# A change to a kernel

A Trainium2 kernel in raw Bass. Each change is traced through the code before it is run; then its result is given, and at the end why.

## The inputs

From the reference program:

~~~python
kernel_name = 'mk_adaln_d1_jaxref_r8_f73b33'
_drawn_inputs = setup_inputs
def setup_inputs(seed: int=0):
    np.random.seed(seed)
    _w = jnp.asarray
    def _L0_attn_setup():
        import jax, jax.numpy as jnp
        import numpy as np
        HEADS = 16
        DIM_HEAD = 128
        SCALE = 16.0
        EPS = 1e-05
        def _layernorm(x, g):
            mu = jnp.mean(x, axis=-1, keepdims=True)
            var = jnp.mean((x - mu) ** 2, axis=-1, keepdims=True)
            return (x - mu) * jax.lax.rsqrt(var + EPS) * g
        def _l2norm(t):
            return t * jax.lax.rsqrt(jnp.sum(t * t, axis=-1, keepdims=True) + 1e-12)
        key = jax.random.key(seed)
        ks = jax.random.split(key, 5)
        B, N, dim = (2, 256, 256)
        hidden = HEADS * DIM_HEAD
        x = jax.random.normal(ks[0], (B, N, dim), dtype=jnp.float32)
        g_norm = jnp.ones((dim,), dtype=jnp.float32)
        Wq = jax.random.normal(ks[1], (dim, hidden), dtype=jnp.float32) * dim ** (-0.5)
        Wkv = jax.random.normal(ks[2], (dim, 2 * DIM_HEAD), dtype=jnp.float32) * dim ** (-0.5)
        Wout = jax.random.normal(ks[3], (hidden, dim), dtype=jnp.float32) * hidden ** (-0.5)
        g_out = jnp.ones((dim,), dtype=jnp.float32)
        return {'x': x, 'g_norm': g_norm, 'Wq': Wq, 'Wkv': Wkv, 'Wout': Wout, 'g_out': g_out}
    _L0_attn_in = _L0_attn_setup()
    def _L0_ffn_setup():
        import jax, jax.numpy as jnp
        import numpy as np
        DIM = 256
        N_EXPERTS = 8
        TOP_K = 2
        key = jax.random.key(seed)
        ks = jax.random.split(key, 5)
        x = jax.random.normal(ks[0], (4, 512, DIM), dtype=jnp.float32)
        W_up = jax.random.normal(ks[1], (DIM, DIM), dtype=jnp.float32) * (1.0 / np.sqrt(DIM))
        W_down = jax.random.normal(ks[2], (DIM, DIM), dtype=jnp.float32) * (1.0 / np.sqrt(DIM))
        W_gate = jax.random.normal(ks[3], (N_EXPERTS, DIM), dtype=jnp.float32) * (1.0 / np.sqrt(DIM))
        W_expert = jax.random.normal(ks[4], (DIM, DIM), dtype=jnp.float32) * (1.0 / np.sqrt(DIM))
        return {'x': x, 'W_up': W_up, 'W_down': W_down, 'W_gate': W_gate, 'W_expert': W_expert}
    _L0_ffn_in = _L0_ffn_setup()
    _L0_c = _w((lambda *s: np.random.randn(*s).astype(np.float32) * 0.05)(16, 256))
    _L0_wmod = _w((lambda *s: np.random.randn(*s).astype(np.float32) * 0.05)(256, 6 * 256) * 256 ** (-0.5))
    _d = {'L0_attn_x': _L0_attn_in['x'], 'L0_attn_g_norm': _L0_attn_in['g_norm'], 'L0_attn_Wq': _L0_attn_in['Wq'], 'L0_attn_Wkv': _L0_attn_in['Wkv'], 'L0_attn_Wout': _L0_attn_in['Wout'], 'L0_attn_g_out': _L0_attn_in['g_out'], 'L0_ffn_W_up': _L0_ffn_in['W_up'], 'L0_ffn_W_down': _L0_ffn_in['W_down'], 'L0_ffn_W_gate': _L0_ffn_in['W_gate'], 'L0_ffn_W_expert': _L0_ffn_in['W_expert'], 'L0_c': _L0_c, 'L0_wmod': _L0_wmod}
    _x0 = _d['L0_attn_x']
    _d['L0_attn_x'] = jax.random.normal(jax.random.fold_in(jax.random.key(seed), 1), (16, 256, 256), dtype=_x0.dtype)
    del _x0
    return _d
def setup_inputs(seed=0):
    import zlib
    import numpy as np
    out = dict(_drawn_inputs(seed))
    spreads = {'L0_attn_g_norm': (1.0, 0.2), 'L0_attn_g_out': (1.0, 0.2)}
    factors = {}
    for name, (base, spread) in spreads.items():
        noise = np.random.default_rng([zlib.crc32(name.encode()), seed]).standard_normal(out[name].shape)
        drawn = base * np.exp(spread * noise) if base else spread * noise
        out[name] = jnp.asarray(drawn.astype(out[name].dtype))
    for name, factor in factors.items():
        out[name] = (out[name] * factor).astype(out[name].dtype)
    return out
~~~

## The kernel

This version passes the check below. Parts that the changes do not touch are left out, as marked.

~~~python
from contextlib import ExitStack
import concourse.bass as bass
from concourse import mybir
F32 = mybir.dt.float32
F32R = mybir.dt.float32r
ALU = mybir.AluOpType
ACT = mybir.ActivationFunctionType
B, N, D = 16, 256, 256
HEADS, DH = 16, 128
P = 128
DC = D // P
PAIRS = B // 2
TOK = 2 * N
KT = N // P
TILES = TOK // P
EXPERTS = 8
EG = D + EXPERTS
# ... lines 18 to 21 left out
NEWTON = 4
P_LN1 = 3 * TILES + NEWTON
# ... lines 24 to 28 left out
E_MOD = 8
MOD_FIX = 13
GATE = 4 + 5
def adaln_block(nc, x, g_norm_pc, wq, wkv, wo, g_out, wup_t, wdown_t, wgate_t, wexp, c_t, wmod, scratch, out):
    x_v = x.rearrange("(u b) (j p) d -> u p b j d", b=2, p=P)
    out_v = out.rearrange("(u b) (j p) d -> u p b j d", b=2, p=P)
    mod_v = scratch.rearrange("(u b) k d -> u b k d", b=2)
    with ExitStack() as ctx:
# ... lines 37 to 40 left out
        def sem(name):
            return ctx.enter_context(nc.semaphore(name))
        ps_q = psum("ps_q", [P, TOK])
        ps_s = psum("ps_s", [P, TOK])
        ps_sim = psum("ps_sim", [P, KT, TOK])
        ps_o = psum("ps_o", [P, TOK])
        ps_out = psum("ps_out", [P, TILES, D])
        ps_x = psum("ps_x", [P, TOK])
        wq_h, wq_l = sb("wq_h", [P, DC, HEADS * DH], F32R), sb("wq_l", [P, DC, HEADS * DH], F32R)
        wo_h, wo_l = sb("wo_h", [P, HEADS, D], F32R), sb("wo_l", [P, HEADS, D], F32R)
        wkv_h, wkv_l = sb("wkv_h", [P, DC, 2 * DH], F32R), sb("wkv_l", [P, DC, 2 * DH], F32R)
        wup_h, wup_l = sb("wup_h", [P, DC, D], F32R), sb("wup_l", [P, DC, D], F32R)
        wdn_h, wdn_l = sb("wdn_h", [P, DC, D], F32R), sb("wdn_l", [P, DC, D], F32R)
        weg_h, weg_l = sb("weg_h", [P, DC, EG], F32R), sb("weg_l", [P, DC, EG], F32R)
        ones = sb("ones", [P, P], F32R)
        ident = sb("ident", [P, P])
        gn = sb("gn", [P, DC])
        xn_h, xn_l = sb("xn_h", [P, DC, TOK], F32R), sb("xn_l", [P, DC, TOK], F32R)
        xc_h, xc_l = sb("xc_h", [P, DC, TOK], F32R), sb("xc_l", [P, DC, TOK], F32R)
        k_h, k_l = sb("k_h", [P, TOK], F32R), sb("k_l", [P, TOK], F32R)
        v_h, v_l = sb("v_h", [P, TILES, DH], F32R), sb("v_l", [P, TILES, DH], F32R)
        xin = sb("xin", [P, 2, KT, D])
        xin_flat = xin[:, :, :, :].rearrange("p b j d -> p (b j d)")
        ksq, kn = xin_flat[:, 0:TOK], xin_flat[:, TOK:2 * TOK]
        kr, vt = ksq, ksq
        ksq_h, ksq_l = sb("ksq_h", [P, TOK], F32R), sb("ksq_l", [P, TOK], F32R)
        mod_a = sb("mod_a", [P, 2, 2, D])
        late = sb("late", [P, 2, 2048])
        mod_b = late[:, 0, :].rearrange("p (b k d) -> p b k d", b=2, k=4)
        xres = late[:, 1, 0:1024].rearrange("p (b j d) -> p b j d", b=2, j=KT)
        ox = late[:, 1, 1024:2048].rearrange("p (b j d) -> p b j d", b=2, j=KT)
        ht_h, ht_l = sb("ht_h", [P, DC, TOK], F32R), sb("ht_l", [P, DC, TOK], F32R)
        rt_h, rt_l = sb("rt_h", [P, DC, TOK], F32R), sb("rt_l", [P, DC, TOK], F32R)
        ex = sb("ex", [P, TILES, EG])
# ... lines 75 to 82 left out
        ss = sb("ss", [P, TOK])
        ss_h, ss_l = sb("ss_h", [P, TOK], F32R), sb("ss_l", [P, TOK], F32R)
        o_work = sb("o_work", [P, 2, TOK])
        rden, on = o_work[:, 0, :], o_work[:, 1, :]
# ... lines 87 to 92 left out
        g_s, g_i, g_w = sb("g_s", [P, TILES]), sb("g_i", [P, TILES]), sb("g_w", [P, TILES])
        c_sb, c_e, c_s = sb("c_sb", [P, DC, B]), sb("c_e", [P, DC, B]), sb("c_s", [P, DC, B])
        gout16 = sq[0:B, 0:D]
        mod_rows = (pr[0:B, :, :].rearrange("b c (k d) -> b (c k) d", d=D),
                    q_work[0:B, 0, :].rearrange("b (k d) -> b k d", d=D))
        c_in, gn_in, gout_in = sem("c_in"), sem("gn_in"), sem("gout_in")
        wmod_in = [sem(f"wmod_in{n}") for n in range(3)]
        wkv_in, w2_in = sem("wkv_in"), sem("w2_in")
        stage_in = [sem("stage_in0"), sem("stage_in1")]
        xin_in, moda_in, xres_in, modb_in = sem("xin_in"), sem("moda_in"), sem("xres_in"), sem("modb_in")
        out_stored, mod_stored = sem("out_stored"), sem("mod_stored")
        const_zero, const_done, ones_done, eps_done = sem("const_zero"), sem("const_done"), sem("ones_done"), sem("eps_done")
        w_hi, w_lo = sem("w_hi"), sem("w_lo")
        wkv_hi, wkv_lo = sem("wkv_hi"), sem("wkv_lo")
        w2_hi, w2_lo = sem("w2_hi"), sem("w2_lo")
        c_exp, c_chain, mod_mm, mod_fix = sem("c_exp"), sem("c_chain"), sem("mod_mm"), sem("mod_fix")
        p_ln, p_mod, p_rs = sem("p_ln"), sem("p_mod"), sem("p_rs")
        xt_tr, xnh_done, xnl_done = sem("xt_tr"), sem("xnh_done"), sem("xnl_done")
        xch_done, xcl_done = sem("xch_done"), sem("xcl_done")
        kproj_done, ksq_done, ksqh_done, ksql_done = sem("kproj_done"), sem("ksq_done"), sem("ksqh_done"), sem("ksql_done")
        ksum_done, kln_done, rk_done, kn_done, kh_done, kl_done = sem("ksum_done"), sem("kln_done"), sem("rk_done"), sem("kn_done"), sem("kh_done"), sem("kl_done")
        vproj_done, vt_done, vtr_done, vh_done, vl_done = sem("vproj_done"), sem("vt_done"), sem("vtr_done"), sem("vh_done"), sem("vl_done")
        qproj_done, sq_done, sqh_done, sql_done = sem("qproj_done"), sem("sq_done"), sem("sqh_done"), sem("sql_done")
        qsum_done, qln_done, rq_done, qn_done, qh_done, ql_done = sem("qsum_done"), sem("qln_done"), sem("rq_done"), sem("qn_done"), sem("qh_done"), sem("ql_done")
        sim_done, exp_done, ph_done, pl_done = sem("sim_done"), sem("exp_done"), sem("ph_done"), sem("pl_done")
        ss_done, ssh_done, ssl_done, den_done = sem("ss_done"), sem("ssh_done"), sem("ssl_done"), sem("den_done")
        av_done, dln_done, rden_done, on_done, oh_done, ol_done = sem("av_done"), sem("dln_done"), sem("rden_done"), sem("on_done"), sem("oh_done"), sem("ol_done")
        out_done = sem("out_done")
        oxa_done, oxd_done, e_ln, e_mod, e_rs = sem("oxa_done"), sem("oxd_done"), sem("e_ln"), sem("e_mod"), sem("e_rs")
# ... lines 122 to 128 stand in the diff
            eng.wait_ge(s, value)
        class Step:
            def __init__(self, t, t16, h, first, last, past=False):
                self.t, self.t16, self.h, self.first, self.last, self.past = t, t16, h, first, last, past
            def n(self, d, per=1, k=None):
                k = per if k is None else k
# ... lines 135 to 140 left out
        def run(eng, step):
            for h in range(HEADS):
                step(Step(0, 0, h, True, False))
            with eng.Fori(1, PAIRS - 1) as t:
                t16 = t * HEADS
                for h in range(HEADS):
                    step(Step(t, t16, h, False, False))
            for h in range(HEADS):
# ... lines 149 to 154 stand in the diff
            def load_x(u):
                sp.wait_ge(kl_done, u)
                sp.wait_ge(vtr_done, u)
                sp.dma_start(xin[:, :, :, :], x_v[u]).then_inc(xin_in, 16)
                sp.dma_start(mod_a[:, :, :, :], mod_v[u, :, 0:2, :].partition_broadcast(P)).then_inc(moda_in, 16)
            def load_late(w):
                after(sp, e_mod, w * E_MOD)
                sp.dma_start(mod_b, mod_v[w, :, 2:6, :].partition_broadcast(P)).then_inc(modb_in, 16)
                sp.dma_start(xres, x_v[w]).then_inc(xres_in, 16)
            def store(w):
                sp.wait_ge(e_mod, w * E_MOD + E_MOD)
                sp.dma_start(out_v[w], ox).then_inc(out_stored, 16)
# ... lines 167 to 169 left out
            for n, place in enumerate((pr, q_work, o_work)):
                sp.dma_start(place[:, :, :], wmod_v[:, :, n * 512:(n + 1) * 512]).then_inc(wmod_in[n], 16)
            sp.dma_start(gout16, g_out.partition_broadcast(B)).then_inc(gout_in, 16)
            sp.dma_start(gn[:, :], g_norm_pc).then_inc(gn_in, 16)
            sp.dma_start(ss[:, :].rearrange("p (c n) -> p c n", c=DC),
                         wkv.rearrange("(c p) n -> p c n", p=P)).then_inc(wkv_in, 16)
            wq_v = wq.rearrange("(c p) n -> c p n", p=P)
# ... lines 177 to 197 stand in the diff
                load_late(t - 1)
                load_x(t + 1)
# ... lines 200 to 208 stand in the diff
                pe.matmul(o, wh, mh, start=start, stop=False, **kw)
                pe.matmul(o, wh, ml, start=False, stop=False, **kw)
                return pe.matmul(o, wl, mh, start=False, stop=stop, **kw)
            def project(o, wh, wl, cols, xh, xl):
                for c in range(DC):
                    last = mm3(o, wh[:, c, cols], wl[:, c, cols], xh[:, c, :], xl[:, c, :], c == 0, c == DC - 1)
                return last
# ... lines 216 to 218 left out
            def scores(s):
# ... lines 220 to 222 left out
                for c in range(KT):
                    after(pe, exp_done, s.n(-1, KT, c + 1))
                    for b in range(2):
                        kt = slice((b * KT + c) * P, (b * KT + c + 1) * P)
                        tok = slice(b * N, (b + 1) * N)
                        last = mm3(ps_sim[:, c, tok], k_h[:, kt], k_l[:, kt], q_h[:, tok], q_l[:, tok], True, True)
# ... lines 229 to 235 left out
            def attend(s):
# ... lines 237 to 241 left out
                for b in range(2):
                    tok = slice(b * N, (b + 1) * N)
                    for c in range(KT):
                        i = b * KT + c
                        last = mm3(ps_o[:, tok], v_h[:, i, :], v_l[:, i, :], pr_h[:, par, c, tok], pr_l[:, par, c, tok],
                                   c == 0, c == KT - 1)
                last.then_inc(av_done, 1)
            def softmax_sums(s):
                pe.wait_ge(ssl_done, s.n(-1))
                if s.has(1):
                    pe.wait_ge(qln_done, s.n(1))
                column_sums(ss_h[:, :], ss_l[:, :]).then_inc(den_done, 1)
# ... lines 254 to 260 left out
            def out_project(s):
                pe.wait_ge(ol_done, s.n(-2))
                if s.h == 2:
                    after(pe, oxa_done, s.t)
                    after(pe, oxd_done, s.t)
                    if s.first:
                        pe.wait_ge(w_lo, 4)
                h = (s.h - 2) % HEADS
                for j in range(TILES):
                    tile = slice(j * P, (j + 1) * P)
                    last = mm3(ps_out[:, j, :], o_h[:, tile], o_l[:, tile], wo_h[:, h, :], wo_l[:, h, :],
                               h == 0 and j % 2 == 0, h == HEADS - 1, skip_group_check=True)
                last.then_inc(out_done, 1)
# ... lines 274 to 287 stand in the diff
                project(ps_x[:, :], wkv_h, wkv_l, slice(0, DH), xn_h, xn_l).then_inc(kproj_done, 1)
            def k_norm(u, s):
                pe.wait_ge(ksql_done, u + 1)
                if s is not None:
# ... lines 292 to 335 stand in the diff
                else:
                    pe.wait_ge(f_done, w * TILES + KT)
# ... lines 338 to 344 stand in the diff
                h, t = s.h, s.t
                if not s.first:
# ... lines 347 to 398 left out
            for n, (place, bank) in enumerate(((pr, ps_sim[:, 0, :]), (q_work, ps_sim[:, 1, :]), (o_work, ps_o[:, :]))):
                pe.wait_ge(wmod_in[n], 16)
                for c in range(DC):
                    last = pe.matmul(bank[0:B, :], c_s[:, c, :], place[:, c, :], start=(c == 0), stop=(c == DC - 1))
                last.then_inc(mod_mm, 1)
            pe.wait_ge(const_done, 1)
            for c in range(DC):
# ... lines 406 to 426 stand in the diff
            h_transpose(w, 1)
            up(w, 0)
# ... lines 429 to 431 left out
            shared(w, 0, True)
            shared(w, 1, True)
        @block.scalar
        def _(act):
            def copy(o, i, **kw):
                return act.activation(o, i, ACT.Copy, **kw)
# ... lines 438 to 454 left out
            def q_rsqrt(s):
                act.wait_ge(qsum_done, s.n(1))
                after(act, qn_done, s.n(0))
                rsqrt(rq, ps_s[:, :], eps_q, qln_done, rq_done, s.n(1))
# ... lines 459 to 466 left out
            def squares(s):
                act.wait_ge(qproj_done, s.n(1))
                after(act, sql_done, s.n(0))
                act.activation(sq[:, :], ps_q[:, :], ACT.Square).then_inc(sq_done, 1)
                after(act, qsum_done, s.n(0))
                act.activation(sq_h[:, :], ps_q[:, :], ACT.Square).then_inc(sqh_done, 1)
            def xn_hi(u, c):
                act.wait_ge(xt_tr, u * DC + c + 1)
# ... lines 475 to 481 stand in the diff
                act.wait_ge(xnh_done, u * DC + DC)
                copy(xc_h[:, :, :], xn_h[:, :, :].bitcast(F32)).then_inc(xch_done, 1)
            def k_squares(u):
                act.wait_ge(kproj_done, u + 1)
                act.activation(ksq, ps_x[:, :], ACT.Square).then_inc(ksq_done, 1)
                act.activation(ksq_h[:, :], ps_x[:, :], ACT.Square).then_inc(ksqh_done, 1)
# ... lines 488 to 497 left out
            def p_rsqrt(u, k):
                ln_rsqrt(ln_p, p_ln, u * P_LN + (k * P_LN1 + 2 * TILES), p_rs, u * 4 + 2 * k)
            def e_rsqrt(w, k):
                ln_rsqrt(ln_e, e_ln, w * E_LN + (k * E_LN1 + 2 * TILES), e_rs, w * 4 + 2 * k)
            def k_hi(u, s):
                act.wait_ge(kn_done, u + 1)
                if s is not None:
                    act.wait_ge(sim_done, s.n(0, KT))
# ... lines 506 to 518 stand in the diff
                copy(ox[:, 0, :, :], ps_out[:, 0:KT, :]).then_inc(oxa_done, 1)
            def h_hi(w, c):
# ... lines 521 to 537 stand in the diff
            def guesses(s):
                h, t = s.h, s.t
                if not s.last:
# ... lines 541 to 589 left out
            def step(s):
# ... lines 591 to 597 left out
                if s.has(1):
                    q_rsqrt(s)
                guesses(s)
                if s.h == 14 and not s.last:
                    x_move(s.t + 1, s)
                consume_a(s)
                ss_hi(s)
# ... lines 605 to 610 stand in the diff
            act.wait_ge(eps_done, 3)
            p_rsqrt(0, 0)
            act.wait_ge(wkv_in, 16)
            copy(wkv_h[:, :, :], ss[:, :].rearrange("p (c n) -> p c n", c=DC)).then_inc(wkv_hi, 1)
            act.wait_ge(stage_in[0], 16)
            copy(wq_h[:, 0, :], late[:, 0, :]).then_inc(w_hi, 1)
            act.wait_ge(stage_in[1], 16)
            copy(wq_h[:, 1, :], late[:, 1, :]).then_inc(w_hi, 1)
            p_rsqrt(0, 1)
            act.wait_ge(gn_in, 16)
            xn_hi(0, 0)
# ... lines 622 to 637 stand in the diff
            o_hi(END[1])
            take_out(PAIRS - 1, END[1])
            e_rsqrt(PAIRS - 1, 0)
            e_rsqrt(PAIRS - 1, 1)
            for c in range(DC):
                h_hi(PAIRS - 1, c)
# ... lines 644 to 649 left out
        def _(dve):
            def sub(o, a, b):
                return dve.tensor_tensor(o, a, b, ALU.subtract)
# ... lines 653 to 683 left out
            def sq_lo(s):
                dve.wait_ge(sqh_done, s.n(1))
                sub(sq_l[:, :], sq[:, :], sq_h[:, :].bitcast(F32)).then_inc(sql_done, 1)
# ... lines 687 to 702 left out
            def first_stats(u, i):
                if i == 0:
                    dve.wait_ge(xin_in, u * 16 + 16)
                ln_stats(xin, i, ln_p, p_ln)
            def first_means(u):
                ln_means(ln_p, p_ln, u * P_LN)
            def first_newton(u):
                newton(ln_p, p_ln, u * P_LN + 2 * TILES, p_rs, u * 4 + 2)
            def p_apply(u, i):
# ... lines 712 to 718 stand in the diff
                ln_means(ln_p, p_ln, u * P_LN + P_LN1)
            def second_newton(u):
# ... lines 721 to 727 stand in the diff
                    dve.wait_ge(qproj_done, s.n(1))
                dve.wait_ge(xnl_done, u * DC + DC)
                dve.tensor_copy(xc_l[:, :, :], xn_l[:, :, :].bitcast(F32)).then_inc(xcl_done, 1)
            def k_norms(u):
                dve.wait_ge(rk_done, u + 1)
                dve.tensor_tensor(kn, ps_x[:, :], kr, ALU.mult).then_inc(kn_done, 1)
            def k_lo(u):
                dve.wait_ge(kh_done, u + 1)
# ... lines 736 to 742 stand in the diff
                after(dve, out_stored, w * 16)
                dve.tensor_copy(ox[:, 1, :, :], ps_out[:, KT:2 * KT, :]).then_inc(oxd_done, 1)
            def third_stats(w, i):
                if i % KT == 0:
                    dve.wait_ge(oxd_done if i else oxa_done, w + 1)
                ln_stats(ox, i, ln_e, e_ln)
# ... lines 749 to 774 left out
            def fourth_apply(w):
                for j in range(KT):
                    normal_tile(ox[:, 1, j, :], xres[:, 1, j, :], ln_e, KT + j).then_inc(e_ln, 1)
            def fourth_scale(w, j):
                scale_tile(ox[:, 0, j, :], xres[:, 0, j, :], ln_e, j, mod_b[:, 0, 2, :]).then_inc(e_ln, 1)
            def fourth_shift(w):
                dve.wait_ge(e_ln, w * E_LN + E_LN1 + E_READY + KT)
                for j in range(KT):
# ... lines 783 to 792 stand in the diff
                dve.memset(g_w[:, :], 0.0)
                for j in range(TILES):
                    dve.max(top[:, j, :], ex[:, j, D:EG]).then_inc(gate, 1)
                dve.wait_ge(gate, w * GATE + 4)
                dve.tensor_tensor(g_d[:, :, :], top[:, :, 0:2], top[:, :, 0:1].to_broadcast([P, TILES, 2]),
                                  ALU.subtract).then_inc(gate, 1)
            def gate_weight(w):
# ... lines 800 to 804 left out
                dve.tensor_tensor(g_r[:, :, :], g_e[:, :, :], g_i[:, :].unsqueeze(2).to_broadcast([P, TILES, 2]),
                                  ALU.mult).then_inc(gate, 1)
                dve.wait_ge(gate, w * GATE + 8)
                dve.tensor_tensor(g_w[:, :], g_r[:, :, 0], g_r[:, :, 1], ALU.add).then_inc(gate, 1)
            def combine(w, b):
                dve.wait_ge(shared_done, w * 2 + b + 1)
                if b == 0:
# ... lines 812 to 818 stand in the diff
                if not s.last:
                    if at == (1, 3):
# ... lines 821 to 926 left out
            def step(s):
# ... lines 928 to 938 left out
                    q_lo(s)
# ... lines 940 to 945 stand in the diff
            dve.memset(fones, ONE).then_inc(ones_done, 1)
# ... lines 947 to 949 left out
            dve.tensor_scalar(c_e[:, :, :], c_e[:, :, :], 1.0, None, ALU.add).then_inc(c_chain, 1)
# ... lines 951 to 953 left out
            dve.tensor_tensor(c_s[:, :, :], c_sb[:, :, :], c_s[:, :, :], ALU.mult).then_inc(c_chain, 1)
            for i in range(TILES):
                first_stats(0, i)
            first_means(0)
# ... lines 958 to 1011 stand in the diff
            take_out(w, END[1])
# ... lines 1013 to 1031 left out
                relu_lo(w, m_)
            gate_top(w)
# ... lines 1034 to 1039 stand in the diff
                return pool.tensor_tensor(o, a, b, op)
            def rows(m):
                return m.unsqueeze(1).to_broadcast([P, KT, D])
            def p_sum(s):
                pool.wait_ge(exp_done, s.n(0, KT))
                after(pool, ssl_done, s.n(-1))
                tt(ss[:, :], pr[:, 0, :], pr[:, 1, :], ALU.add).then_inc(ss_done, 1)
# ... lines 1047 to 1052 left out
            def modulate_in(u, b, k):
                if k == 0:
                    pool.wait_ge(p_ln, u * P_LN + (P_LN1 - TILES + (b + 1) * KT))
                    pool.wait_ge(moda_in, u * 16 + 16)
                    tt(xin[:, b, :, :], xin[:, b, :, :], rows(mod_a[:, b, 1, :]), ALU.mult).then_inc(p_mod, 1)
                else:
                    pool.wait_ge(p_mod, u * P_MOD + (2 * b + 1))
                    tt(xin[:, b, :, :], xin[:, b, :, :], rows(mod_a[:, b, 0, :]), ALU.add).then_inc(p_mod, 1)
            def ksq_lo(u):
                pool.wait_ge(ksqh_done, u + 1)
                tt(ksq_l[:, :], ksq, ksq_h[:, :].bitcast(F32), ALU.subtract).then_inc(ksql_done, 1)
# ... lines 1064 to 1079 left out
            def finish(w, b, k):
                if k == 0:
                    pool.wait_ge(f_done, w * TILES + (b + 1) * KT)
                    tt(ox[:, b, :, :], ox[:, b, :, :], rows(mod_b[:, b, 3, :]), ALU.mult).then_inc(e_mod, 1)
                else:
                    pool.wait_ge(e_mod, w * E_MOD + (4 + 2 * b + 1))
                    tt(ox[:, b, :, :], ox[:, b, :, :], xres[:, b, :, :], ALU.add).then_inc(e_mod, 1)
# ... lines 1087 to 1110 left out
                between(s, 1)
            pool.memset(ident[:, :], 0.0).then_inc(const_zero, 1)
# ... lines 1113 to 1125 stand in the diff
                src = stage2[:, 0:DC * n].rearrange("p (c n) -> p c n", c=DC)
                pool.wait_ge(w2_in, 32 + 16 * i)
# ... lines 1128 to 1135 stand in the diff
            w = PAIRS - 1
            for k in range(2):
# ... lines 1138 to 1146 stand in the diff
    import concourse.bacc as bacc
    from concourse.bass_utils import run_bass_kernel_spmd
    nc = bacc.Bacc("TRN2", target_bir_lowering=False, num_devices=1)
    arrays = {
        "x": L0_attn_x, "g_norm_pc": np.transpose(np.reshape(L0_attn_g_norm, (DC, P))), "wq": L0_attn_Wq, "wkv": L0_attn_Wkv, "wo": L0_attn_Wout,
        "g_out": L0_attn_g_out, "wup_t": np.transpose(L0_ffn_W_up), "wdown_t": np.transpose(L0_ffn_W_down),
# ... lines 1153 to 1157 left out
    scratch = nc.dram_tensor("modulation", (B, 6, D), F32, kind="Internal").ap()
# ... lines 1159 to 1162 left out
~~~

## The check

Each version is built for the chip and then run in the instruction-level simulator with its race detector on. The run must end, and the outputs must be finite and agree with the reference within bounds. A version can fail by a data race, a semaphore race, a deadlock, NaN or inf, wrong values, a read of memory that it has not written, or a refusal by the build. The simulator fills memory that was never written with NaN and refuses most reads of bytes that still belong to an earlier tile.

## Change 1, to the kernel above

~~~diff
--- before.py
+++ after.py
@@ -122,7 +122,8 @@
         h_tr, hh_done, hl_done = sem("h_tr"), sem("hh_done"), sem("hl_done")
         up_done, rh_done, rl_done = sem("up_done"), sem("rh_done"), sem("rl_done")
         xg_done, ex_done, gate, gate_exp = sem("xg_done"), sem("ex_done"), sem("gate"), sem("gate_exp")
-        shared_done, f_done = sem("shared_done"), sem("f_done")
+        shared_done, f_done, tail_done = sem("shared_done"), sem("f_done"), sem("tail_done")
+        start_mod = sem("start_mod")
         def after(eng, s, value):
             if isinstance(value, int) and value <= 0:
                 return
@@ -149,6 +150,24 @@
                 step(Step(PAIRS - 1, (PAIRS - 1) * HEADS, h, False, True))
         END = [Step(PAIRS, PAIRS * HEADS, h, False, True, past=True) for h in range(2)]
         START = [Step(0, 0, h, False, False) for h in (-2, -1)]
+        def start(u):
+            return isinstance(u, int) and u == 0
+        def final(w):
+            return isinstance(w, int) and w == PAIRS - 1
+        def xt_bank(u, c):
+            return ps_q[:, :] if start(u) and c == 1 else ps_x[:, :]
+        def v_bank(u):
+            return ps_out[:, 0:KT, :].rearrange("p j d -> p (j d)") if start(u) else ps_x[:, :]
+        def vtr_bank(u):
+            return ps_out[:, KT:TILES, :].rearrange("p j d -> p (j d)") if start(u) else ps_x[:, :]
+        def vt_place(u):
+            return on if start(u) else vt
+        def ht_bank(w, c):
+            return (ps_q, ps_s)[c][:, :] if final(w) else ps_x[:, :]
+        def pair_bank(w, i):
+            return ps_sim[:, i, :] if final(w) else ps_x[:, :]
+        def ex_bank(w, j):
+            return ((ps_q, ps_s, ps_o, ps_x)[j] if final(w) else ps_x)[:, 0:EG]
         block = ctx.enter_context(nc.Block())
         @block.sync
         def _(sp):
@@ -177,21 +196,27 @@
             wo_v = wo.rearrange("(g h p) n -> g p h n", g=2, p=P)
             for i in range(2):
                 sp.dma_start(late[:, i, :], wq_v[i]).then_inc(stage_in[i], 16)
-            sp.wait_ge(mod_stored, 32)
-            sp.dma_start(mod_a[:, :, :, :], mod_v[0, :, 0:2, :].partition_broadcast(P)).then_inc(moda_in, 16)
-            for i in range(2):
-                sp.wait_ge(w_lo, i + 1)
-                sp.dma_start(late[:, i, :].rearrange("p (h n) -> p h n", n=D), wo_v[i]).then_inc(stage_in[i], 16)
             stage2 = ex[:, :, :].rearrange("p j n -> p (j n)")
-            for i, w in enumerate((None, wup_t, wdown_t)):
+            def load_w2(i, w):
                 after(sp, w2_lo, i)
-                if w is None:
+                if i == 0:
                     place = stage2[:, 0:DC * EG].rearrange("p (c n) -> p c n", c=DC)
-                    sp.dma_start(place[:, :, 0:D], wexp.rearrange("(c p) n -> p c n", p=P)).then_inc(w2_in, 16)
+                    sp.dma_start(place[:, :, 0:D], w.rearrange("(c p) n -> p c n", p=P)).then_inc(w2_in, 16)
                     sp.dma_start(place[:, :, D:EG], wgate_t.rearrange("(c p) n -> p c n", p=P)).then_inc(w2_in, 16)
                 else:
                     sp.dma_start(stage2[:, 0:DC * D].rearrange("p (c n) -> p c n", c=DC),
                                  w.rearrange("(c p) n -> p c n", p=P)).then_inc(w2_in, 16)
+            def load_wo(i):
+                sp.wait_ge(w_lo, i + 1)
+                sp.dma_start(late[:, i, :].rearrange("p (h n) -> p h n", n=D), wo_v[i]).then_inc(stage_in[i], 16)
+            load_w2(0, wexp)
+            sp.wait_ge(mod_stored, 16)
+            sp.dma_start(mod_a[:, :, :, :], mod_v[0, :, 0:2, :].partition_broadcast(P)).then_inc(moda_in, 16)
+            load_w2(1, wup_t)
+            load_wo(0)
+            load_w2(2, wdown_t)
+            load_wo(1)
+            sp.wait_ge(mod_stored, 48)
             load_x(1)
             sp.wait_ge(w_lo, 4)
             with sp.Fori(1, PAIRS - 1) as t:
@@ -200,9 +225,13 @@
                 store(t - 1)
             load_late(PAIRS - 2)
             store(PAIRS - 2)
-            load_late(PAIRS - 1)
-            store(PAIRS - 1)
-            sp.wait_ge(out_stored, 16 * PAIRS)
+            w = PAIRS - 1
+            load_late(w)
+            sp.wait_ge(e_mod, w * E_MOD + 6)
+            sp.dma_start(out_v[w][:, 0], ox[:, 0, :, :]).then_inc(out_stored, 16)
+            sp.wait_ge(tail_done, 2)
+            sp.dma_start(out_v[w][:, 1], ox[:, 1, :, :]).then_inc(out_stored, 16)
+            sp.wait_ge(out_stored, 16 * (PAIRS + 1))
         @block.tensor
         def _(pe):
             def mm3(o, wh, wl, mh, ml, start, stop, **kw):
@@ -274,14 +303,14 @@
             def x_transpose(u, c, first):
                 if c == 0:
                     pe.wait_ge(p_ln, u * P_LN + P_LN)
-                if isinstance(u, int) and u == 0:
-                    after(pe, xnl_done, c)
-                elif first:
-                    pe.wait_ge(xnl_done, u * DC + c) if c else pe.wait_ge(vl_done, u)
-                else:
-                    pe.wait_ge(f_done, (u - 1) * TILES) if c else pe.wait_ge(ex_done, (u - 1) * TILES)
+                if not start(u):
+                    if first:
+                        pe.wait_ge(xnl_done, u * DC + c) if c else pe.wait_ge(vl_done, u)
+                    else:
+                        pe.wait_ge(f_done, (u - 1) * TILES) if c else pe.wait_ge(ex_done, (u - 1) * TILES)
                 for i in range(TILES):
-                    last = pe.transpose(ps_x[:, i * P:(i + 1) * P], xin[:, i // KT, i % KT, c * P:(c + 1) * P], ident[:, :])
+                    last = pe.transpose(xt_bank(u, c)[:, i * P:(i + 1) * P], xin[:, i // KT, i % KT, c * P:(c + 1) * P],
+                                        ident[:, :])
                 last.then_inc(xt_tr, 1)
             def k_project(u):
                 pe.wait_ge(xnl_done, u * DC + DC)
@@ -292,44 +321,49 @@
                     after(pe, dln_done, s.n(-1))
                 column_sums(ksq_h[:, :], ksq_l[:, :]).then_inc(ksum_done, 1)
             def v_project(u):
-                pe.wait_ge(kn_done, u + 1)
-                project(ps_x[:, :], wkv_h, wkv_l, slice(DH, 2 * DH), xn_h, xn_l).then_inc(vproj_done, 1)
+                if not start(u):
+                    pe.wait_ge(kn_done, u + 1)
+                project(v_bank(u), wkv_h, wkv_l, slice(DH, 2 * DH), xn_h, xn_l).then_inc(vproj_done, 1)
             def v_transpose(u):
                 pe.wait_ge(vt_done, u + 1)
                 for i in range(TILES):
-                    last = pe.transpose(ps_x[:, i * P:(i + 1) * P], vt[:, i * P:(i + 1) * P], ident[:, :])
+                    last = pe.transpose(vtr_bank(u)[:, i * P:(i + 1) * P], vt_place(u)[:, i * P:(i + 1) * P], ident[:, :])
                 last.then_inc(vtr_done, 1)
             def h_transpose(w, c):
                 if c == 0:
                     pe.wait_ge(e_ln, w * E_LN + E_LN)
                     pe.wait_ge(e_mod, w * E_MOD + 4)
-                    if isinstance(w, int) and w == PAIRS - 1:
-                        pe.wait_ge(f_done, w * TILES)
-                    else:
+                    if not final(w):
                         pe.wait_ge(vl_done, w + 2)
-                else:
+                elif not final(w):
                     pe.wait_ge(hl_done, w * DC + c)
                 for i in range(TILES):
-                    last = pe.transpose(ps_x[:, i * P:(i + 1) * P], ox[:, i // KT, i % KT, c * P:(c + 1) * P], ident[:, :])
+                    last = pe.transpose(ht_bank(w, c)[:, i * P:(i + 1) * P], ox[:, i // KT, i % KT, c * P:(c + 1) * P],
+                                        ident[:, :])
                 last.then_inc(h_tr, 1)
             def up(w, m):
                 if m == 0:
                     pe.wait_ge(hl_done, w * DC + DC)
-                else:
+                elif not final(w):
                     pe.wait_ge(rl_done, w * DC + m)
-                project(ps_x[:, :], wup_h, wup_l, slice(m * P, (m + 1) * P), ht_h, ht_l).then_inc(up_done, 1)
+                project(pair_bank(w, m), wup_h, wup_l, slice(m * P, (m + 1) * P), ht_h, ht_l).then_inc(up_done, 1)
             def expert(w, j):
-                if j == 0:
-                    pe.wait_ge(rl_done, w * DC + DC)
-                else:
-                    pe.wait_ge(ex_done, w * TILES + j)
+                if not final(w):
+                    if j == 0:
+                        pe.wait_ge(rl_done, w * DC + DC)
+                    else:
+                        pe.wait_ge(ex_done, w * TILES + j)
+                elif j == TILES - 1:
+                    pe.wait_ge(f_done, w * TILES)
                 tile = slice(j * P, (j + 1) * P)
                 for c in range(DC):
-                    last = mm3(ps_x[:, 0:EG], ht_h[:, c, tile], ht_l[:, c, tile], weg_h[:, c, :], weg_l[:, c, :],
+                    last = mm3(ex_bank(w, j), ht_h[:, c, tile], ht_l[:, c, tile], weg_h[:, c, :], weg_l[:, c, :],
                                c == 0, c == DC - 1)
                 last.then_inc(xg_done, 1)
-            def shared(w, b, last):
-                if b == 0 and last:
+            def shared(w, b, last_pair):
+                if final(w):
+                    pe.wait_ge(rl_done, w * DC + DC)
+                elif b == 0 and last_pair:
                     pe.wait_ge(ex_done, w * TILES + TILES)
                 elif b == 0:
                     pe.wait_ge(xnl_done, (w + 2) * DC + 1)
@@ -338,7 +372,7 @@
                 for j in range(KT):
                     tile = slice((b * KT + j) * P, (b * KT + j + 1) * P)
                     for c in range(DC):
-                        last = mm3(ps_x[:, j * D:(j + 1) * D], rt_h[:, c, tile], rt_l[:, c, tile],
+                        last = mm3(pair_bank(w, b)[:, j * D:(j + 1) * D], rt_h[:, c, tile], rt_l[:, c, tile],
                                    wdn_h[:, c, :], wdn_l[:, c, :], c == 0, c == DC - 1)
                 last.then_inc(shared_done, 1)
             def piece_a(s):
@@ -406,21 +440,22 @@
                 x_transpose(0, c, True)
             pe.wait_ge(wkv_lo, 1)
             k_project(0)
+            pe.wait_ge(mod_fix, MOD_FIX)
+            v_project(0)
             pe.wait_ge(ones_done, 2)
-            k_norm(0, None)
-            v_project(0)
-            v_transpose(0)
             pe.wait_ge(w_lo, 2)
             pe.wait_ge(xch_done, 1)
             pe.wait_ge(xcl_done, 1)
             q_project(START[0])
+            k_norm(0, None)
+            v_transpose(0)
             pe.wait_ge(kln_done, 1)
             q_norm(START[1])
             q_project(START[1])
             run(pe, step)
             attend(END[0])
+            softmax_sums(END[0])
             out_project(END[0])
-            softmax_sums(END[0])
             out_project(END[1])
             w = PAIRS - 1
             h_transpose(w, 0)
@@ -475,7 +510,7 @@
                 if c == 0:
                     after(act, vproj_done, u)
                     after(act, xcl_done, u)
-                copy(xn_h[:, c, :], ps_x[:, :], scale=gn[:, c:c + 1]).then_inc(xnh_done, 1)
+                copy(xn_h[:, c, :], xt_bank(u, c), scale=gn[:, c:c + 1]).then_inc(xnh_done, 1)
             def x_move(u, s):
                 if s is not None:
                     act.wait_ge(qproj_done, s.n(1))
@@ -506,13 +541,14 @@
                 copy(k_h[:, :], kn).then_inc(kh_done, 1)
             def v_copy(u):
                 act.wait_ge(vproj_done, u + 1)
-                act.wait_ge(kn_done, u + 1)
-                copy(vt, ps_x[:, :]).then_inc(vt_done, 1)
+                if not start(u):
+                    act.wait_ge(kn_done, u + 1)
+                copy(vt_place(u), v_bank(u)).then_inc(vt_done, 1)
             def v_hi(u, s):
                 act.wait_ge(vtr_done, u + 1)
                 if s is not None:
                     after(act, av_done, s.n(-1))
-                copy(v_h[:, :, :].rearrange("p i d -> p (i d)"), ps_x[:, :]).then_inc(vh_done, 1)
+                copy(v_h[:, :, :].rearrange("p i d -> p (i d)"), vtr_bank(u)).then_inc(vh_done, 1)
             def take_out(w, s):
                 act.wait_ge(out_done, s.n(-2))
                 after(act, out_stored, w * 16)
@@ -521,17 +557,17 @@
                 act.wait_ge(h_tr, w * DC + c + 1)
                 if c == 0:
                     after(act, xg_done, w * TILES)
-                copy(ht_h[:, c, :], ps_x[:, :]).then_inc(hh_done, 1)
+                copy(ht_h[:, c, :], ht_bank(w, c)).then_inc(hh_done, 1)
             def relu_hi(w, m):
                 act.wait_ge(up_done, w * DC + m + 1)
                 if m == 0:
                     after(act, shared_done, w * 2)
-                act.activation(rt_h[:, m, :], ps_x[:, :], ACT.Relu).then_inc(rh_done, 1)
+                act.activation(rt_h[:, m, :], pair_bank(w, m), ACT.Relu).then_inc(rh_done, 1)
             def take_expert(w, j):
                 act.wait_ge(xg_done, w * TILES + j + 1)
                 if j == 0:
                     after(act, f_done, w * TILES)
-                copy(ex[:, j, :], ps_x[:, 0:EG]).then_inc(ex_done, 1)
+                copy(ex[:, j, :], ex_bank(w, j)).then_inc(ex_done, 1)
             def gate_exps(w):
                 act.wait_ge(gate, w * GATE + 5)
                 act.activation(g_e[:, :, :], g_d[:, :, :], ACT.Exp).then_inc(gate_exp, 1)
@@ -605,6 +641,9 @@
                 if s.has(-1):
                     den_recip(s)
                 consume_b(s)
+            def wo_hi(i):
+                act.wait_ge(stage_in[i], 32)
+                copy(wo_h[:, 8 * i:8 * (i + 1), :], late[:, i, :].rearrange("p (h n) -> p h n", n=D)).then_inc(w_hi, 1)
             act.preload_act_table_set("natural_log_exp_and_others")
             act.wait_ge(c_in, 16)
             act.activation(c_e[:, :, :], c_sb[:, :, :], ACT.Exp, scale=-1.0).then_inc(c_exp, 1)
@@ -622,16 +661,15 @@
             xn_hi(0, 1)
             x_move(0, None)
             k_squares(0)
+            v_copy(0)
+            act.wait_ge(mod_stored, 48)
+            wo_hi(0)
+            squares(START[1])
             k_rsqrt(0)
-            v_copy(0)
             k_hi(0, None)
             v_hi(0, None)
-            for i in range(2):
-                act.wait_ge(stage_in[i], 32)
-                copy(wo_h[:, 8 * i:8 * (i + 1), :], late[:, i, :].rearrange("p (h n) -> p h n", n=D)).then_inc(w_hi, 1)
-                if i == 0:
-                    squares(START[1])
-                    q_rsqrt(START[1])
+            q_rsqrt(START[1])
+            wo_hi(1)
             run(act, step)
             o_hi(END[0])
             den_recip(END[0])
@@ -712,7 +750,7 @@
                 x_i = xin[:, i // KT, i % KT, :]
                 normal_tile(x_i, x_i, ln_p, i).then_inc(p_ln, 1)
             def second_stats(u, i):
-                if i % KT == 0:
+                if i % KT == 0 and not (start(u) and i == 0):
                     dve.wait_ge(p_mod, u * P_MOD + 2 * (i // KT) + 2)
                 ln_stats(xin, i, ln_p, p_ln)
             def second_means(u):
@@ -721,7 +759,7 @@
                 newton(ln_p, p_ln, u * P_LN + P_LN1 + 2 * TILES, p_rs, u * 4 + 4)
             def xn_lo(u, c):
                 dve.wait_ge(xnh_done, u * DC + c + 1)
-                dve.scalar_tensor_tensor(xn_l[:, c, :], ps_x[:, :], gn[:, c:c + 1], xn_h[:, c, :].bitcast(F32),
+                dve.scalar_tensor_tensor(xn_l[:, c, :], xt_bank(u, c), gn[:, c:c + 1], xn_h[:, c, :].bitcast(F32),
                                          ALU.mult, ALU.subtract).then_inc(xnl_done, 1)
             def x_move(u, s):
                 if s is not None:
@@ -736,7 +774,7 @@
                 sub(k_l[:, :], kn, k_h[:, :].bitcast(F32)).then_inc(kl_done, 1)
             def v_lo(u):
                 dve.wait_ge(vh_done, u + 1)
-                sub(v_l[:, :, :].rearrange("p i d -> p (i d)"), ps_x[:, :],
+                sub(v_l[:, :, :].rearrange("p i d -> p (i d)"), vtr_bank(u),
                     v_h[:, :, :].rearrange("p i d -> p (i d)").bitcast(F32)).then_inc(vl_done, 1)
             def take_out(w, s):
                 dve.wait_ge(out_done, w * HEADS + HEADS)
@@ -783,10 +821,10 @@
                     shift_tile(ox[:, 0, j, :], ox[:, 0, j, :], ln_e, j, mod_b[:, 0, 1, :]).then_inc(e_ln, 1)
             def h_lo(w, c):
                 dve.wait_ge(hh_done, w * DC + c + 1)
-                sub(ht_l[:, c, :], ps_x[:, :], ht_h[:, c, :].bitcast(F32)).then_inc(hl_done, 1)
+                sub(ht_l[:, c, :], ht_bank(w, c), ht_h[:, c, :].bitcast(F32)).then_inc(hl_done, 1)
             def relu_lo(w, m):
                 dve.wait_ge(rh_done, w * DC + m + 1)
-                dve.scalar_tensor_tensor(rt_l[:, m, :], ps_x[:, :], 0.0, rt_h[:, m, :].bitcast(F32),
+                dve.scalar_tensor_tensor(rt_l[:, m, :], pair_bank(w, m), 0.0, rt_h[:, m, :].bitcast(F32),
                                          ALU.max, ALU.subtract).then_inc(rl_done, 1)
             def gate_top(w):
                 dve.wait_ge(ex_done, w * TILES + TILES)
@@ -812,7 +850,8 @@
                     dve.wait_ge(gate, w * GATE + GATE)
                 for j in range(KT):
                     i = b * KT + j
-                    dve.scalar_tensor_tensor(ox[:, b, j, :], ex[:, i, 0:D], g_w[:, i:i + 1], ps_x[:, j * D:(j + 1) * D],
+                    dve.scalar_tensor_tensor(ox[:, b, j, :], ex[:, i, 0:D], g_w[:, i:i + 1],
+                                             pair_bank(w, b)[:, j * D:(j + 1) * D],
                                              ALU.mult, ALU.add).then_inc(f_done, 1)
             def between(s, slot):
                 t, at = s.t, (s.h, slot)
@@ -940,6 +979,15 @@
                 between(s, 3)
                 if s.has(-1):
                     o_norm(s)
+            def wq_lo(i):
+                dve.wait_ge(w_hi, i + 1)
+                sub(wq_l[:, i, :], late[:, i, :], wq_h[:, i, :].bitcast(F32)).then_inc(w_lo, 1)
+            def wo_lo(i):
+                dve.wait_ge(w_hi, i + 3)
+                sub(wo_l[:, 8 * i:8 * (i + 1), :], late[:, i, :].rearrange("p (h n) -> p h n", n=D),
+                    wo_h[:, 8 * i:8 * (i + 1), :].bitcast(F32)).then_inc(w_lo, 1)
+            def rows(m):
+                return m.unsqueeze(1).to_broadcast([P, KT, D])
             dve.memset(eps_ln[:, :], LN_EPS).then_inc(eps_done, 1)
             dve.memset(eps_q[:, :], L2_EPS / (SCALE * SCALE) * ONE).then_inc(eps_done, 1)
             dve.memset(eps_k[:, :], L2_EPS * ONE).then_inc(eps_done, 1)
@@ -958,54 +1006,64 @@
             first_newton(0)
             for i in range(TILES):
                 p_apply(0, i)
-            dve.wait_ge(wkv_hi, 1)
-            sub(wkv_l[:, :, :], ss[:, :].rearrange("p (c n) -> p c n", c=DC), wkv_h[:, :, :].bitcast(F32)).then_inc(wkv_lo, 1)
             banks = (ps_sim[0:B, 0, :], ps_sim[0:B, 1, :], ps_o[0:B, :])
-            m = mod_a[0:B, :, :, :].rearrange("b e k d -> b (e k) d")
-            dve.wait_ge(mod_mm, 3)
-            dve.wait_ge(gout_in, 16)
-            n_fix = 0
+            fixed = 0
             def row(k):
                 return mod_rows[k // 4][:, k % 4, :]
             def fix(ins):
-                nonlocal n_fix
-                n_fix += 1
+                nonlocal fixed
+                fixed += 1
                 ins.then_inc(mod_fix, 1)
-                dve.wait_ge(mod_fix, n_fix)
+            dve.wait_ge(mod_mm, 1)
             fix(dve.tensor_copy(row(0), banks[0][:, 0:D]))
             fix(dve.tensor_scalar(row(1), banks[0][:, D:2 * D], 1.0, None, ALU.add))
-            for k, src in ((2, banks[1][:, 0:D]), (5, banks[2][:, D:2 * D])):
-                fix(dve.tensor_scalar(m[:, 0, :], src, 0.0, 2.0, ALU.is_ge, ALU.mult))
-                fix(dve.scalar_tensor_tensor(m[:, 1, :], m[:, 0, :], -1.0, src, ALU.add, ALU.mult))
-                fix(dve.tensor_scalar(m[:, 1, :], m[:, 1, :], 0.25, None, ALU.max))
-                fix(dve.scalar_tensor_tensor(row(k), m[:, 0, :], -1.0, m[:, 1, :], ALU.add, ALU.mult))
+            dve.wait_ge(wkv_hi, 1)
+            sub(wkv_l[:, :, :], ss[:, :].rearrange("p (c n) -> p c n", c=DC), wkv_h[:, :, :].bitcast(F32)).then_inc(wkv_lo, 1)
+            dve.wait_ge(mod_mm, 3)
+            dve.wait_ge(gout_in, 16)
+            dve.wait_ge(wkv_lo, 1)
+            gates = ((2, banks[1][:, 0:D], ss[0:B, 0:D]), (5, banks[2][:, D:2 * D], ss[0:B, D:2 * D]))
+            for k, g, two in gates:
+                fix(dve.tensor_scalar(two, g, 0.0, 2.0, ALU.is_ge, ALU.mult))
+            fix(dve.tensor_copy(row(3), banks[1][:, D:2 * D]))
+            dve.wait_ge(mod_fix, fixed - 1)
+            for k, g, two in gates:
+                fix(dve.scalar_tensor_tensor(row(k), two, -1.0, g, ALU.add, ALU.mult))
+            fix(dve.tensor_scalar(row(4), banks[2][:, 0:D], 1.0, None, ALU.add))
+            dve.wait_ge(mod_fix, fixed - 1)
+            for k, g, two in gates:
+                fix(dve.tensor_scalar(row(k), row(k), 0.25, None, ALU.max))
+            dve.wait_ge(mod_fix, fixed)
+            for k, g, two in gates:
+                fix(dve.scalar_tensor_tensor(row(k), two, -1.0, row(k), ALU.add, ALU.mult))
+            dve.wait_ge(mod_fix, fixed)
             fix(dve.tensor_tensor(row(2), row(2), gout16, ALU.mult))
-            fix(dve.tensor_copy(row(3), banks[1][:, D:2 * D]))
-            fix(dve.tensor_scalar(row(4), banks[2][:, 0:D], 1.0, None, ALU.add))
-            assert n_fix == MOD_FIX
-            for i in range(2):
-                dve.wait_ge(w_hi, i + 1)
-                sub(wq_l[:, i, :], late[:, i, :], wq_h[:, i, :].bitcast(F32)).then_inc(w_lo, 1)
+            assert fixed == MOD_FIX
+            dve.wait_ge(moda_in, 16)
+            dve.wait_ge(p_ln, P_LN1)
+            for k, op in ((1, ALU.mult), (0, ALU.add)):
+                dve.tensor_tensor(xin[:, 0, :, :], xin[:, 0, :, :], rows(mod_a[:, 0, k, :]), op).then_inc(start_mod, 1)
+                dve.wait_ge(start_mod, 2 - k)
             for i in range(TILES):
                 second_stats(0, i)
             second_means(0)
             second_newton(0)
             for i in range(TILES):
                 p_apply(0, i)
+            wq_lo(0)
             dve.wait_ge(gn_in, 16)
             xn_lo(0, 0)
             xn_lo(0, 1)
             x_move(0, None)
+            wq_lo(1)
             k_norms(0)
+            sq_lo(START[1])
             k_lo(0)
             v_lo(0)
-            sq_lo(START[1])
+            wo_lo(0)
             q_norms(START[1])
             q_lo(START[1])
-            for i in range(2):
-                dve.wait_ge(w_hi, i + 3)
-                sub(wo_l[:, 8 * i:8 * (i + 1), :], late[:, i, :].rearrange("p (h n) -> p h n", n=D),
-                    wo_h[:, 8 * i:8 * (i + 1), :].bitcast(F32)).then_inc(w_lo, 1)
+            wo_lo(1)
             run(dve, step)
             o_norm(END[0])
             w = PAIRS - 1
@@ -1034,6 +1092,10 @@
             gate_weight(w)
             combine(w, 0)
             combine(w, 1)
+            dve.wait_ge(f_done, w * TILES + TILES)
+            dve.tensor_tensor(ox[:, 1, :, :], ox[:, 1, :, :], rows(mod_b[:, 1, 3, :]), ALU.mult).then_inc(tail_done, 1)
+            dve.wait_ge(tail_done, 1)
+            dve.tensor_tensor(ox[:, 1, :, :], ox[:, 1, :, :], xres[:, 1, :, :], ALU.add).then_inc(tail_done, 1)
         @block.gpsimd
         def _(pool):
             def tt(o, a, b, op):
@@ -1113,13 +1175,8 @@
             pool.wait_ge(const_zero, 1)
             pool.affine_select(out=ident[:, :], in_=ident[:, :], compare_op=ALU.not_equal, fill=1.0, base=0,
                                pattern=[[-1, P]], channel_multiplier=1).then_inc(const_done, 1)
-            pool.wait_ge(mod_fix, MOD_FIX)
-            pool.dma_start(scratch[:, 0:4, :], mod_rows[0]).then_inc(mod_stored, 16)
-            pool.dma_start(scratch[:, 4:6, :], mod_rows[1]).then_inc(mod_stored, 16)
-            for b in range(2):
-                for k in range(2):
-                    modulate_in(0, b, k)
-            ksq_lo(0)
+            pool.wait_ge(mod_fix, 2)
+            pool.dma_start(scratch[:, 0:2, :], mod_rows[0][:, 0:2, :]).then_inc(mod_stored, 16)
             def split2(i):
                 stage2 = ex[:, :, :].rearrange("p j n -> p (j n)")
                 hi, lo, n = ((weg_h, weg_l, EG), (wup_h, wup_l, D), (wdn_h, wdn_l, D))[i]
@@ -1128,8 +1185,18 @@
                 pool.tensor_copy(hi[:, :, :], src).then_inc(w2_hi, 1)
                 pool.wait_ge(w2_hi, i + 1)
                 tt(lo[:, :, :], src, hi[:, :, :].bitcast(F32), ALU.subtract).then_inc(w2_lo, 1)
-            for i in range(3):
-                split2(i)
+            split2(0)
+            pool.wait_ge(mod_fix, MOD_FIX)
+            pool.dma_start(scratch[:, 2:4, :], mod_rows[0][:, 2:4, :]).then_inc(mod_stored, 16)
+            pool.dma_start(scratch[:, 4:6, :], mod_rows[1]).then_inc(mod_stored, 16)
+            pool.wait_ge(p_ln, P_LN1)
+            pool.wait_ge(moda_in, 16)
+            for k, op in ((1, ALU.mult), (0, ALU.add)):
+                tt(xin[:, 1, :, :], xin[:, 1, :, :], rows(mod_a[:, 1, k, :]), op).then_inc(p_mod, 2)
+                pool.wait_ge(p_mod, 2 * (2 - k))
+            split2(1)
+            ksq_lo(0)
+            split2(2)
             run(pool, step)
             o_lo(END[0])
             o_lo(END[1])
@@ -1138,9 +1205,8 @@
                 residual(w, k)
             for k in range(2):
                 modulate_mlp(w, k)
-            for b in range(2):
-                for k in range(2):
-                    finish(w, b, k)
+            for k in range(2):
+                finish(w, 0, k)
 def kernel(L0_attn_x, L0_attn_g_norm, L0_attn_Wq, L0_attn_Wkv, L0_attn_Wout, L0_attn_g_out, L0_ffn_W_up,
            L0_ffn_W_down, L0_ffn_W_gate, L0_ffn_W_expert, L0_c, L0_wmod):
     import numpy as np
~~~

### Trace

1. The diff, in order.
   - New semaphores `tail_done`, `start_mod`; bank helpers sending pair 0 and pair 7 to `ps_q`, `ps_s`, `ps_out`, `ps_sim`, `ps_o`, with `vt` to `on`.
   - Sync: `load_w2` and `load_wo` interleaved; the wait on `mod_stored` becomes 16, later 48; the last store is split in two.
   - PE: transposes, projections, experts and shared use the helpers; several waits go for pair 0 or 7; prologue reordered; `softmax_sums(END[0])` moved up.
   - ACT: helper banks, `wo_hi`, a wait `mod_stored` 48, new prologue order.
   - DVE: modulation rows regrouped with scratch in `ss`, half of the first modulation of `xin`, weight splits moved, tail for `ox[:, 1]`.
   - Pool: scratch stored by three DMAs instead of two, `split2` spread out, `p_mod` raised by 2, `finish` for b=0 only.

2. Start banks. `xt_bank(0, 1)` is `ps_q`, so transpose c=1 need not wait for c=0's readers. `k_project(0)` overwrites `ps_x` after `xnl_done` 2, and xn_lo itself follows `xnh_done`. `q_project(START[0])` overwrites `ps_q` after `xch_done` and `xcl_done`, which follow both readers. `v_bank(0)` and `vtr_bank(0)` are `[P, 2, 256]` fp32 halves of `ps_out`, 2048 bytes each, one bank apiece. Could the first `out_project` overwrite v while it is read? It waits `w_lo` 4, raised by `wo_lo(1)`, which DVE issues after `v_lo(0)`; v_lo waits `vh_done`. Ordered.

3. `vt_place(0)` is `on`, the second half of `o_work`, where the third `wmod` slice was loaded. `v_project(0)` follows `mod_fix` 13, itself after `mod_mm` 3, so the PE has read that slice before `v_copy(0)` overwrites it.

4. DVE modulation rows. The first two fixes need only `mod_mm` 1: they read `ps_sim[:, 0]` while PE fills `ps_sim[:, 1]` and `ps_o`, separate banks. They overwrite `pr`, whose matmul has completed. Counts: 2, then two gates and row 3 make 5, wait 4; two products and row 4 make 8, wait 7; two maxima make 10, wait 10; two more make 12, wait 12; the last makes 13 = `MOD_FIX`. Scratch `ss[0:B, ...]` is written after `wkv_hi` and `wkv_lo`, its two readers. The values equal the old ones: sign times max(sign times g, 0.25).

5. First modulation. DVE multiplies and adds `xin[:, 0]`, with `start_mod` waits 1 and 2; Pool does `xin[:, 1]` with `p_mod` 2 then 4. `second_stats(0, 0)` reads what DVE waited for; i=2 waits `p_mod` 0 + 2 + 2 = 4. The total for pair 0 is still 4, which the later `2 * b + 1` targets continue from. It closes.

6. Is there a cycle in the prologue? SP: wexp, `mod_stored` 16, mod_a, `w2_lo` 1, `w_lo` 1, `w2_lo` 2, `w_lo` 2. Pool's `split2(0)` needs only `w2_in` 32. `w_lo` 1 comes from `wq_lo(0)`, after DVE's second normalisation, which needs mod_a and Pool's `p_mod`; both precede. ACT's `wo_hi(0)` needs `load_wo(0)`; DVE reaches `wq_lo(1)` without needing `wo_hi`. `k_norm(0)` needs `ksq_lo(0)`, which Pool issues after `split2(1)`, fed before `load_wo(0)`. No cycle appears.

7. Pool's stores, with real numbers. `pool.wait_ge(mod_fix, 2)` then `pool.dma_start(scratch[:, 0:2, :], ...).then_inc(mod_stored, 16)`. After `split2(0)` and `pool.wait_ge(mod_fix, MOD_FIX)` come two more DMAs, both `.then_inc(mod_stored, 16)`. SP does `sp.wait_ge(mod_stored, 16)` and reads `mod_v[0, :, 0:2, :]`. Must the first DMA be complete before the second is issued? Between them Pool waits on `w2_in` (SP loads), its own `w2_hi`, and `mod_fix` 13. DVE reaches 13 through `mod_mm` 3, `gout_in`, `wkv_hi` and `wkv_lo`; none needs `mod_stored` or `moda_in`. So no wait orders the first store's completion before the second or third issue.

8. Can queue order close it? All three come from Pool. The Trainium skill's DMA page says that DMAs through one engine or queue are not ordered in completion, that each transfer's semaphore climbs by engine completions, and that two DMAs in flight sharing a semaphore can let a wait pass before the first has landed. So value 16 can be made of, say, 12 increments from the first and 4 from the second. SP's wait can then be met by different increments, and the load of `mod_a` could read scratch rows 0:2 not yet stored. The old code had two stores and waited for 32, the full total; the 48 waits here are likewise full totals. Only the 16 is partial. The other in-flight loads, `wmod_in[n]` and `stage_in[i]`, have one semaphore each.

9. Other partial DMA waits. `w2_in` 32 takes both wexp and wgate loads; the third load waits `w2_lo` 1, so it is ordered. `stage_in[i]` second load follows `w_lo`, after the readers of the first. The two last stores share `out_stored`, but only the total 16 * 9 = 144 is awaited after them, and earlier targets reach 112 beforehand.

10. Tail. The final transposes go to `ps_q` and `ps_s`; `up` to `ps_sim`; `up(w, 0)` waits `hl_done` for both transposes, so experts 0 and 1 reuse read banks. Expert 3 in `ps_x` waits `f_done` w * TILES. `shared` waits `rl_done` before reusing `ps_sim`. Pool's b=0 `finish` ends at `e_mod` +6, which SP awaits; DVE's b=1 half ends at `tail_done` 2, also awaited. Some PE lines between `up` and `shared` are left out, so their exact order is not claimed.

11. Weighing: banks, values and progress hold in the printed lines. The fault is the wait for 16 on `mod_stored`, with three 16-increments, the later two not ordered after the first or after that wait. It stands whatever the timing, since the order is missing from the program. The scratch read that it guards would be a data race as its consequence, but the ambiguous wait is met first. The forecast is a semaphore race on `mod_stored`.

Verdict before the run: it fails with a semaphore race (chance of passing: 12 in 100).

### Result

The version failed with a semaphore race.

~~~text
SemaphoreRace: Pool (I-6982) increments semaphore 115:mod_stored from 16 to 32 and is not ordered after SP (I-65)'s wait for it >= 16, which can be met by Pool (I-6976) (incremented it to 16) and also by this update: on hardware the wait may pass after either.
~~~

## Trying a fix

Steps 7 and 8 found this: I-6976 is Pool's store of rows 0:2, I-6982 its next store, I-65 SP's wait for 16. The second increment must be ordered after the first; one Pool wait supplies that, keeping the early store and both totals of 48.

~~~diff
--- before.py
+++ after.py
@@ -1187,4 +1187,5 @@
                 tt(lo[:, :, :], src, hi[:, :, :].bitcast(F32), ALU.subtract).then_inc(w2_lo, 1)
             split2(0)
+            pool.wait_ge(mod_stored, 16)
             pool.wait_ge(mod_fix, MOD_FIX)
             pool.dma_start(scratch[:, 2:4, :], mod_rows[0][:, 2:4, :]).then_inc(mod_stored, 16)
~~~

Only the first store can raise `mod_stored` to 16, so Pool's wait orders both later increments after the one that SP counts. The first store needs only `mod_fix` 2 and has been issued already, so the wait adds no cycle; the totals stay 48. The last two stores share the semaphore, but only 48 is awaited afterwards. The main risk is a second fault in the reordered prologue or tail, partly in left-out lines. Chance of passing: 83 in 100.

The patched version passed the check.

The run confirms that one Pool wait removes the semaphore race; the patched version was not run on a chip. It cures the fault: Pool now issues the later stores only once the first has landed, and the waits for 48 remain full totals. It gives up the possible overlap of the first store with those two. That I-6982 is the next store is likely from the message and the code: it raises `mod_stored` from 16 to 32, only Pool's three stores raise that semaphore, and they are issued in the order printed.

## Why change 1 failed

The case turns on which increments can make up a count, a rule that the message gives and that the Trainium skill's DMA page supports: two in-flight DMAs on one semaphore can fill a count before the first has landed. Before the change there were two stores and the wait was for 32, their full total.

A chip could load `mod_a` from rows not yet stored; not run.

The trace in hindsight. The forecast was right. Steps 7 and 8 decided it, and both hold: the wait for 16 was the partial target. Recounted: `mod_fix` is awaited at 2 by Pool, stands at 5, 8, 10, 12 and 13 after DVE's later groups, `out_stored` ends at 16 * 9 = 144, and `e_mod` is awaited at +6. Step 10 rested partly on left-out lines and said so; step 5's claim about later `p_mod` targets also needs `P_MOD`, whose value is not printed. The patched version keeps the bank, prologue and tail changes, which settles those doubts for the check only.

To carry over. When a wait counts only some of the DMAs that raise a semaphore, check that every increment it does not count is ordered after the wait or after the increments it counts. Where one is not, give the early group its own semaphore, or order the later issue behind the wait or behind the completion of the DMAs that it counts.
